# A change to a kernel

A Trainium2 kernel in raw Bass. Each change is traced through the code before it is run; then its result is given, and at the end why.

## The inputs

From the reference program:

~~~python
kernel_name = 'mk_decoder_postln_d1_seqx_r8_88cdb5'
~~~

The reference program's inputs, by name, type and shape:

~~~text
x: float32 [8, 256, 128]
ctx_1024: float32 [8, 512, 128]
L0_attn_ln_gamma: float32 [128]
L0_attn_ln_beta: float32 [128]
L0_attn_w_qkv: float32 [128, 3072]
L0_attn_w_out: float32 [1024, 128]
L0_attn_log_temp: float32 [1]
L0_xattn_Wq: float32 [128, 128]
L0_xattn_bq: float32 [128]
L0_xattn_Wk: float32 [128, 128]
L0_xattn_bk: float32 [128]
L0_xattn_Wv: float32 [128, 128]
L0_xattn_bv: float32 [128]
L0_xattn_ln_gamma: float32 [128]
L0_xattn_ln_beta: float32 [128]
L0_ffn_W1: float32 [512, 128]
L0_ffn_b1: float32 [512]
L0_ffn_W2: float32 [128, 512]
L0_ffn_b2: float32 [128]
~~~

## The kernel

This version passes the check below. Parts that the changes do not touch are left out, as marked.

~~~python
from contextlib import ExitStack
import numpy as np
import concourse.bass as bass
from concourse import mybir
F32, BF16 = mybir.dt.float32, mybir.dt.bfloat16
I16, U16, I32 = mybir.dt.int16, mybir.dt.uint16, mybir.dt.int32
ALU = mybir.AluOpType
ACT = mybir.ActivationFunctionType
AX = mybir.AxisListType
P = 128
B, N, D = 8, 256, 128
S = 512
HEADS, DH = 16, 64
# ... lines 14 to 18 left out
UNIT = 1024
BANK = 512
# ... lines 21 to 33 left out
def head_of(g, pos):
    return 4 * g + 2 * (pos % 2) + pos // 2
def decoder_layer(nc, x, ctx_in, at_g, at_b, w_qkv, w_out, log_temp, x_wq, x_bq, x_wk, x_bk, x_wv,
# ... lines 37 to 39 left out
    with ctx:
# ... lines 41 to 55 left out
        ps = ctx.enter_context(nc.psum_tensor("ps", [P, 8, BANK], F32))
        def sem(name):
            if name not in sems:
                sems[name] = ctx.enter_context(nc.semaphore(name))
            return sems[name]
# ... lines 61 to 69 left out
        gram = at(8, [B, D + 1], F32)
        cs_col = gram[:, :, D]
        xm = at(28, [B, D], F32)
        xbv_rows = at(32, [D], BF16)[0:3 * B]
        xw_n = at(62.5, [3, D], F32)
        w_qkv_i = at(64, [3 * INNER], I16)
        hT_i = at(84, [TOK], I16)
        diag6 = at(88, [6, P], F32)
# ... lines 78 to 80 left out
        abs_t = at(160, [3, UNIT], BF16)
        run_max = at(168, [3, UNIT], BF16)
# ... lines 83 to 129 left out
        ident = sb("ident", [P, P])
# ... lines 131 to 141 left out
        bv_sel = bv_fine[0:B].rearrange("p (b d) -> p b d", d=D)
        fine_ring = [at(184, [2, UNIT], I16), at(188, [2, UNIT], I16),
                     bv_fine[:].bitcast(I16).rearrange("p (u n) -> p u n", n=UNIT)]
        bk_sel = sb("bk_sel", [B, B, D])
        bkv = sb("bkv", [B, 2, D])
# ... lines 147 to 150 left out
        xw_T = sb("xw_T", [P, 2, D])
# ... lines 152 to 193 left out
        QKV_UNITS = 12
# ... lines 195 to 200 left out
        O_RING = 3
# ... lines 202 to 212 left out
        def _(sp):
# ... lines 214 to 219 left out
            sp.dma_start(ctx_sb[:, :, 0:D], ctx_in.rearrange("b (c p) d -> p (b c) d", p=P)).then_inc(sem("ctx_loaded"), 16)
            qk_g = qk.rearrange("p b g s n -> p (b g) s n")
            t_g = t_fine.rearrange("p b g j n -> p (b g) j n")
            def stage_group(phase, grp, slot):
                sp.wait_ge(sem(f"dots_{phase}_unit"), 2 * grp + 2)
                sp.dma_start(stage[:, slot], qk_g[:, grp]).then_inc(sem(f"staged_{phase}{slot}"), 16)
# ... lines 226 to 230 left out
            with sp.Fori(0, B * GROUPS // STAGES - 1) as it:
# ... lines 232 to 273 left out
        def _(pool):
            pl = nc.gpsimd
# ... lines 276 to 280 left out
            pl.memset(ones[:], 1.0)
            pl.memset(ones_b[:], 1.0)
            pl.memset(ones_bf[:], 1.0)
            pl.memset(minus[:], -OFFSET)
            pl.memset(ident[:], 0.0)
            link(pl.memset(mask[:], float(1.0 / np.sqrt(XDH))))
            link(pl.affine_select(out=ident[:], in_=ident[:], compare_op=ALU.not_equal, fill=1.0,
                                  base=0, pattern=[[-1, P]], channel_multiplier=1))
            m3 = mask[:].rearrange("p (h e) -> p h e", h=XHEADS)
            link(pl.affine_select(out=m3, in_=m3, compare_op=ALU.is_ge, fill=0.0, base=0,
                                  pattern=[[-XDH, XHEADS], [0, XDH]], channel_multiplier=1))
            link(pl.affine_select(out=m3, in_=m3, compare_op=ALU.is_ge, fill=0.0, base=XDH - 1,
                                  pattern=[[XDH, XHEADS], [0, XDH]], channel_multiplier=-1))
            pl.memset(col("eps"), EPS)
            pl.memset(col("floor"), FLOOR)
            pl.memset(fine_c[:], FINE)
            pl.memset(s512[:], float(S))
            pl.tensor_scalar(ident_b[:], ident[:], 1.0, 0.0, ALU.mult, ALU.add).then_inc(sem("consts"), 1)
            pl.memset(ctx_sb[:, :, D:D + 1], 1.0).then_inc(sem("ctx_ones"), 1)
            pool.wait_ge(sem("lt_loaded"), 16)
            link(pl.tensor_scalar(col("lt"), lt[:], 88.0, -80.0, ALU.min, ALU.max))
            link(pl.tensor_scalar(k_i[:], col("lt"), float(np.log2(np.e)), 0.0, ALU.mult, ALU.add))
            link(pl.tensor_scalar(col("k"), k_i[:], 1.0, 0.0, ALU.mult, ALU.add))
            hi = 0.693359375
            lo = float(np.log(2.0) - hi)
            link(pl.tensor_scalar(col("khi"), col("k"), -hi, 0.0, ALU.mult, ALU.add))
            link(pl.tensor_tensor(col("r0"), col("lt"), col("khi"), ALU.add))
            link(pl.tensor_scalar(col("klo"), col("k"), -lo, 0.0, ALU.mult, ALU.add))
            link(pl.tensor_tensor(col("r"), col("r0"), col("klo"), ALU.add))
            link(pl.tensor_scalar(col("p"), col("r"), 1.0 / 40320, 1.0 / 5040, ALU.mult, ALU.add))
            for f in (720.0, 120.0, 24.0, 6.0, 2.0, 1.0, 1.0):
                link(pl.tensor_tensor(col("p"), col("p"), col("r"), ALU.mult))
                link(pl.tensor_scalar(col("p"), col("p"), 1.0, 1.0 / f, ALU.mult, ALU.add))
# ... lines 314 to 323 stand in the diff
                link(pl.tensor_scalar(xbv_bf[:, k], rest[:], 1.0, 0.0, ALU.mult, ALU.add))
                ins = pl.tensor_scalar(xbv_parts[:, k], xbv_bf[:, k], 1.0, 0.0, ALU.mult, ALU.add)
                if k < 2:
                    link(ins)
                    link(pl.tensor_tensor(xbv_rest[:], rest[:], xbv_parts[:, k], ALU.subtract))
                    rest = xbv_rest
            ins.then_inc(sem("xbv_parts"), 1)
            pool.sem_inc(sem("fine"), 4)
            def fine_unit(unit):
                grp, u = unit // 2, unit % 2
                slot = grp % FINE_RING
                if u == 0 and grp >= FINE_RING:
                    pool.wait_ge(sem(f"transposed{slot}"), 16 * (grp // FINE_RING))
                pool.wait_ge(sem("row_scale"), unit + 1)
                for pos in range(4):
                    ins = pl.tensor_scalar(fine_ring[slot][:, u, pos * N:(pos + 1) * N],
                                           e_ring[:, unit % 4, pos], r_now[:, unit % 4, pos:pos + 1], FLOOR,
                                           ALU.mult, ALU.add)
                ins.then_inc(sem("fine"), 1)
            for unit in range(B * DOT_UNITS):
                fine_unit(unit)
            def x1_beta(q):
                pool.wait_ge(sem("x1_part"), 4)
                pool.wait_ge(sem("x1_part_act"), 4)
                pl.tensor_tensor(x1b[:, 4 * q:4 * q + 4], x1[:, 4 * q:4 * q + 4],
                                 gb_x[:, 1:2].to_broadcast((P, 4, D)), ALU.add).then_inc(sem("x1b_ready"), 1)
            def gamma_n2(q):
                pool.wait_ge(sem("n2_ready"), q + 1)
                pl.tensor_tensor(t1[:, 4 * q:4 * q + 4], t2[:, 4 * q:4 * q + 4],
                                 gb_x[:, 0:1].to_broadcast((P, 4, D)), ALU.mult).then_inc(sem("n2_scaled"), 1)
            def x2_b2(q):
                pool.wait_ge(sem("x2_ready"), q + 1)
                pool.wait_ge(sem("x2_ready_act"), q + 1)
                pl.tensor_tensor(x2b[:, 4 * q:4 * q + 4], x2[:, 4 * q:4 * q + 4],
# ... lines 358 to 363 left out
            pool.wait_ge(sem("hid_inv"), 1)
            pl.tensor_scalar(hid_i[:, 2], hid[:, 2], col("inv"), 0.0, ALU.mult, ALU.add)\
                .then_inc(sem("hid_i_pool"), 1)
        @block.tensor
        def _(pe):
            te = nc.tensor
            def mm(o_, l_, r_, start=True, stop=True):
                return te.matmul(o_, l_, r_, start=start, stop=stop)
            n_across = [0]
            def across_bf(bank):
                n_across[0] += 1
                pe.wait_ge(sem("diagonals"), n_across[0])
                mm(ps[:, bank, 0:P], ones_bf[:], diag_b[:, 0]).then_inc(sem("across"), 1)
            def across(bank, src, n):
                n_across[0] += 1
                pe.wait_ge(sem("diagonals"), n_across[0])
                for k in range(0, n, 4):
                    m = min(4, n - k)
                    last = mm(ps[:, bank + k // 4, 0:m * P],
                              ones[:], src[:, k:k + m].rearrange("p k n -> p (k n)"))
                last.then_inc(sem("across"), 1)
            pe.wait_ge(sem("consts"), 1)
            across(7, diag6, 2)
            for q in range(4):
                pe.wait_ge(sem("xn_ready"), q + 1)
                pe.wait_ge(sem("xn_act"), q + 1)
                for t in range(4 * q, 4 * q + 4):
                    last = te.transpose(ps[:, t // 4, (t % 4) * P:(t % 4 + 1) * P], xn[:, t], ident[:])
                if q % 2:
# ... lines 393 to 441 stand in the diff
            hT_t = hT_codes.rearrange("p (g k n) -> p g k n", g=GROUPS, k=4)
            def qkv_unit(gi, u, slot):
                for k in range(2):
                    if u < 8:
                        jj, kind, half = u // 4, (u // 2) % 2, u % 2
                        tok = half * UNIT + k * BANK
                        last = mm(ps[:, 2 * slot + k, :], w5[:, kind, gi, jj], hT_codes[:, tok:tok + BANK])
                    else:
                        last = mm(ps[:, 2 * slot + k, :], hT_t[:, gi, u - 8], w_v[:, k * BANK:(k + 1) * BANK])
                return last
            def free_slot(i, u, n, ring, dve, act_sem, dve_sem):
                acts, dves = split(n, dve)
                old = u - ring
                back = 1 if old < 0 else 0
                old %= n
                if old in dves:
                    pe.wait_ge(sem(dve_sem), (i + 1 - back) * len(dves) + rank(old, dves))
                else:
                    pe.wait_ge(sem(act_sem), (i + 1 - back) * len(acts) + rank(old, acts))
            pe.wait_ge(sem("w_codes"), 1)
            pe.wait_ge(sem("hT_codes"), 1)
            first = {1: ("hT_codes", 2), 2: ("w_codes", 2), 8: ("w_codes", 3)}
# ... lines 464 to 469 stand in the diff
                    ctx_work(gi * QKV_UNITS + u)
            pe.sem_inc(sem("dots_max_unit"), 2 * STAGES)
            def kv_main(half):
                mm(ps[:, 6 + half, :], xw_T[:, 0], a1[:, 4 * half:4 * half + 4].rearrange("p b d -> p (b d)"),
                   True, False)
            def kv_bias(half):
                for b in range(4 * half, 4 * half + 4):
                    last = mm(ps[:, 6 + half, (b % 4) * P:(b % 4 + 1) * P], bk_sel[:, b], r2,
                              False, b % 4 == 3)
                last.then_inc(sem("kv_ps"), 1)
            def xm_half(half):
                mm(ps[:, 6 + half, :], xw_n[:, 0], kvm[:, 4 * half:4 * half + 4].rearrange("p b d -> p (b d)"),
                   True, False)
                mm(ps[:, 6 + half, :], ident[:], ident[:].rearrange("p (o d) -> p o d", o=1).to_broadcast((P, 4, D)),
                   False, True).then_inc(sem("xm_ps"), 1)
            def xbv_part(part):
                for b in range(4 * part, 4 * part + 4):
                    last = mm(ps[:, 6, b:b + 1], kvm[:, b], xbq_col[:])
                last.then_inc(sem("xbv_ps"), 1)
            for gi in range(GROUPS):
                for u in range(QKV_UNITS):
                    n = gi * QKV_UNITS + u
                    if n < QKV_RING:
                        free_slot(GROUPS - 1, QKV_UNITS + n, QKV_UNITS, QKV_MAX_RING, QKV_MAX_DVE,
                                  "qkv_max_act", "qkv_max_dve")
                    else:
                        free_slot(gi, u, QKV_UNITS, QKV_RING, QKV_CODE_DVE, "qkv_code_act", "qkv_code_dve")
                    qkv_unit(gi, u, u % QKV_RING).then_inc(sem("qkv_code_unit"), 1)
# ... lines 498 to 523 left out
            def dots_unit(u, slot):
                cq, st = u % 2, stage[:, u // 2]
                for pos in (0, 2, 1, 3):
                    part = slice(DH * (pos // 2), DH * (pos // 2) + DH)
                    last = mm(ps[:, 2 * slot + pos // 2, (pos % 2) * N:(pos % 2 + 1) * N],
                              st[part, pos % 2, cq * P:(cq + 1) * P], st[part, 2 + pos % 2, :])
                return last
            with pe.Fori(0, B) as b:
# ... lines 532 to 539 left out
            te.transpose(ps[0:3 * B, 6, 0:D], xbv_parts[:].rearrange("p k b -> p (k b)"), ident[:])\
                .then_inc(sem("xbv_T_ps"), 1)
            pe.sem_inc(sem("dots_codes_unit"), 2 * STAGES)
            pe.sem_inc(sem("y_ready_u"), 3)
            across_bf(7)
            with pe.Fori(0, B) as b:
# ... lines 546 to 550 left out
            across(0, diag, 1)
# ... lines 552 to 554 left out
            for grp in range(B * GROUPS):
                b, g = grp // GROUPS, grp % GROUPS
                nth = grp // 2
                bank = 2 * (nth % O_RING) + g % 2
                if g % 2 == 0 and nth >= O_RING:
                    pe.wait_ge(sem("o_read"), nth - O_RING + 1)
                pe.wait_ge(sem("t_codes"), grp + 1)
                tc_ = t_codes[grp % 4].rearrange("p (c o m) n -> p c o m n", c=2, o=4)
                for pj in range(2):
                    pair = 2 * g + pj
                    cols = slice(pj * N, (pj + 1) * N)
                    for mc in range(2):
                        mm(ps[:, bank, cols], v_codes[:, 2 * b + mc, pair * P:(pair + 1) * P], minus[:],
                           mc == 0, False)
                    for mc in range(2):
                        for odd in range(2):
                            pos = 2 * odd + pj
                            hd = head_of(g, pos)
                            last = mm(ps[DH * odd:DH * odd + DH, bank, cols],
                                      v_codes[:, 2 * b + mc, hd * DH:(hd + 1) * DH],
                                      tc_[:, :, pos, mc, :], False, mc == 1)
                last.then_inc(sem("av_group"), 1)
                if grp == 6:
                    across(6, diag[:, 1:4], 3)
                if grp == 23:
                    pe.wait_ge(sem("mlp_codes"), 1)
                    b7 = ps[:, 7].bitcast(BF16).rearrange("p (k n) -> p k n", n=P)
                    for k in range(HC):
                        te.transpose(b7[:, k], w1_n[:, k], ident_b[:])
                    for k in range(HC):
                        last = te.transpose(b7[:, 4 + k], w2_n[:, k * P:(k + 1) * P], ident_b[:])
                    last.then_inc(sem("mlp_T_ps"), 1)
# ... lines 587 to 589 left out
            for b in range(B):
                pe.wait_ge(sem("o_codes_odd" if b % 2 else "o_codes"), b // 2 + 1)
                for cq in range(2):
                    t = 2 * b + cq
                    for j in range(8):
                        last = mm(ps[:, t // 4, (t % 4) * P:(t % 4 + 1) * P],
                                  o_codes[:, b, 2, j, cq * P:(cq + 1) * P], w_out_codes[:, j], j == 0, j == 7)
                if b % 2 == 1:
                    last.then_inc(sem("proj_bank"), 1)
            across(4, diag, 1)
            def transpose_x1(q):
                pe.wait_ge(sem("x1_part"), q + 1)
                pe.wait_ge(sem("x1_part_act"), q + 1)
                for t in range(4 * q, 4 * q + 4):
                    last = te.transpose(ps[:, 4 + t // 4, (t % 4) * P:(t % 4 + 1) * P], x1[:, t], ident[:])
                last.then_inc(sem("x1T_ps"), 1)
            def cross_attention(q):
                pe.wait_ge(sem("x1T_ready"), q + 1)
                rows = xbv_again[:, 2 * q:2 * q + 2].rearrange("k b (o d) -> k b o d", o=1)
                mm(ps[:, q].rearrange("p (b o d) -> p b o d", b=2, o=2), ones_b[:],
                   rows.to_broadcast((3, 2, 2, D)), True, False)
                for t in range(4 * q, 4 * q + 4):
                    last = mm(ps[:, t // 4, (t % 4) * P:(t % 4 + 1) * P], x1T[:, t * P:(t + 1) * P],
                              xm_again[:, t // 2], False, t % 4 == 3)
                last.then_inc(sem("att_ps"), 1)
# ... lines 615 to 621 left out
            across(4, diag, 2)
            b67 = ps[:, 6:8].rearrange("p a n -> p (a n)").bitcast(BF16).rearrange("p (k n) -> p k n", n=P)
            for h in range(2):
                pe.wait_ge(sem("x2_codes"), h + 1)
                for t in range(8 * h, 8 * h + 8):
                    last = te.transpose(b67[:, t], x2_c[:, t], ident_b[:])
                last.then_inc(sem("x2T_ps"), 1)
            for u in range(2 * HC):
# ... lines 630 to 633 left out
                    pe.wait_ge(sem("gelu_done"), u - 3)
                for k in range(2):
                    tok = h * UNIT + k * BANK
                    last = mm(ps[:, 2 * (u % 4) + k, :], w1T[:, hc * P:(hc + 1) * P], x2T[:, tok:tok + BANK])
                last.then_inc(sem("hid_ps"), 1)
            across(4, diag, 2)
            pe.wait_ge(sem("hid_codes"), HC)
            for t in range(TILES):
                for k in range(HC):
                    last = mm(ps[:, t // 4, (t % 4) * P:(t % 4 + 1) * P], hid_c[:, k, t * P:(t + 1) * P],
                              w2T[:, k], k == 0, k == HC - 1)
                if t % 4 == 3:
                    last.then_inc(sem("mlp_ps"), 1)
        @block.scalar
        def _(act):
            sc = nc.scalar
            act.dma_start(gbc[:, 0:1], at_g[:, None]).then_inc(sem("gb_loaded"), 16)
            act.dma_start(gbc[:, 1:2], at_b[:, None]).then_inc(sem("gb_loaded"), 16)
            act.dma_start(bkv[:, 0], x_bk[None, :].to_broadcast((B, D))).then_inc(sem("bkv_loaded"), 16)
            act.dma_start(bkv[:, 1], x_bv[None, :].to_broadcast((B, D))).then_inc(sem("bkv_loaded"), 16)
            for k, src in enumerate((x_wq, x_wk, x_wv)):
                act.dma_start(xw_n[:, k], src).then_inc(sem("xw_loaded"), 16)
            act.dma_start(lt[:], log_temp[None, :].to_broadcast((P, 1))).then_inc(sem("lt_loaded"), 16)
            act.dma_start(xbq_col[:], x_bq[:, None]).then_inc(sem("xbq_loaded"), 16)
            act.dma_start(b1_col[:], b1.rearrange("(c p) -> p c", p=P)).then_inc(sem("b1_loaded"), 16)
            def sqrt_of(name):
                act.wait_ge(sem(name + "_var"), 1)
                sc.activation(sd[:], mv[:, :, 1], ACT.Sqrt, bias=col("eps"), scale=1.0)\
                    .then_inc(sem(name + "_sd"), 1)
# ... lines 663 to 672 stand in the diff
                for t in range(4 * q + 2, 4 * q + 4):
                    ins = sc.activation(xn[:, t], x_in[:, t], ACT.Identity, scale=rsd[:, t:t + 1], bias=nmr0[:, t:t + 1])
                ins.then_inc(sem("xn_act"), 1)
            act.wait_ge(sem("gb_codes"), 1)
            for half in range(2):
                act.wait_ge(sem("xnT_ps"), half + 1)
                sc.activation(hT[:, half * UNIT:(half + 1) * UNIT],
# ... lines 680 to 701 stand in the diff
            def qkv_max_units():
                acts, _ = split(QKV_UNITS, QKV_MAX_DVE)
                act.sem_inc(sem("qkv_max_act"), len(acts))
                for gi in range(GROUPS):
                    for k, u in enumerate(acts):
                        n, nth = gi * QKV_UNITS + u, gi * len(acts) + k
# ... lines 708 to 727 stand in the diff
            act.wait_ge(sem("qkv_scale"), 1)
            for gi in range(GROUPS):
                for k, u in enumerate(acts):
                    nth = gi * len(acts) + k
                    act.wait_ge(sem("qkv_code_unit"), gi * QKV_UNITS + u + 1)
                    act.wait_ge(sem("cast_a"), nth + 1)
                    s = 2 * (u % QKV_RING)
                    sc.activation(code_i[:, k % 4], ps[:, s:s + 2].rearrange("p a n -> p (a n)"), ACT.Identity,
                                  scale=col("g_qkv"), bias=col("floor")).then_inc(sem("qkv_code_act"), 1)
                    if nth == 18:
                        act.wait_ge(sem("xm_ps"), 2)
                        sc.activation(xm.rearrange("p b d -> p (b d)"), ps[:, 6:8].rearrange("p a n -> p (a n)"),
                                      ACT.Copy).then_inc(sem("xm_ready"), 1)
                    if nth == 25:
                        act.wait_ge(sem("xbv_ps"), 2)
                        sc.activation(xbv_col[:], ps[:, 6, 0:B], ACT.Copy).then_inc(sem("xbv_ready"), 1)
            act.wait_ge(sem("dots_grow"), 1)
            max_units("dots", DOT_UNITS, B, DOT_MAX_DVE, DOT_RING, col("temp_grow"))
            act.wait_ge(sem("xbv_T_ps"), 1)
            sc.activation(xbv_rows, ps[0:3 * B, 6, 0:D], ACT.Copy).then_inc(sem("xbv_rows"), 1)
            sc.activation(col("warm"), col("eps"), ACT.Exp)
            act.wait_ge(sem("dots_scale"), 1)
            act.sem_inc(sem("exp_done"), 4)
            scale_reg = act.alloc_register("s_dots_bits")
            act.reg_load(scale_reg, col("s_dots")[0:1].bitcast(I32))
            with act.Fori(0, B) as b:
                for u in range(DOT_UNITS):
                    unit = b * DOT_UNITS + u
                    if u % 2 == 0:
                        act.wait_ge(sem("neg_max"), b * 4 + u // 2 + 1)
                    act.wait_ge(sem("fine"), unit + 1)
                    for pos in range(4):
                        ins = sc.activation(e_ring[:, u % 4, pos], y_ring[:, u % 4, pos], ACT.Exp,
                                            scale=scale_reg, bias=neg_max[:, u % 4, pos:pos + 1],
                                            accum_out=row_sums[:, bass.ds(unit * 4 + pos, 1)])
                    ins.then_inc(sem("exp_done"), 1)
            act.wait_ge(sem("fine"), B * DOT_UNITS + 4)
            for nth in range(2 * B):
                bank = 2 * (nth % O_RING)
                src = ps[:, bank:bank + 2].rearrange("p a n -> p (a n)")
                act.wait_ge(sem("av_group"), 2 * nth + 2)
                if nth >= 4:
                    act.wait_ge(sem("o_folded"), max(nth - 4, 1))
                if nth < 2 * B - 1:
                    sc.activation(abs_o[nth % 4], src, ACT.Abs, scale=GROW).then_inc(sem("o_abs"), 1)
                else:
                    act.wait_ge(sem("o_last"), 2)
                sc.activation(o_pair(nth // 4, nth % 4), src, ACT.Copy).then_inc(sem("o_read"), 1)
                if nth == 12:
                    act.wait_ge(sem("mlp_T_ps"), 1)
                    b7 = ps[:, 7].bitcast(BF16)
                    sc.activation(w1T[:], b7[:, 0:HID], ACT.Copy)
                    sc.activation(w2T[:].rearrange("p k n -> p (k n)"), b7[:, HID:2 * HID], ACT.Copy)\
# ... lines 781 to 783 left out
            for bb in range(B // 2):
                sc.activation(o_iv[:, bb, 1], o_fv[:, bb, 1], ACT.Identity, scale=col("g_o"),
                              bias=col("floor")).then_inc(sem("o_i_act"), 1)
            sc.activation(col("warm"), col("eps"), ACT.Sqrt)
            act.wait_ge(sem("proj_scale"), 1)
            for q in range(4):
                sc.activation(p_i[:, 4 * q:4 * q + 4].rearrange("p t d -> p (t d)"), ps[:, q, :],
                              ACT.Identity, scale=col("g_proj"), bias=col("floor")).then_inc(sem("p_i"), 1)
            def sqrt_part(name, q):
                act.wait_ge(ln_sem(name, "var"), ln_count(name, q))
                sc.activation(sd[:, 4 * q:4 * q + 4], mv[:, 4 * q:4 * q + 4, 1], ACT.Sqrt, bias=col("eps"),
                              scale=1.0).then_inc(ln_sem(name, "sd"), 1)
            def x1T_part(q):
                act.wait_ge(sem("x1T_ps"), q + 1)
                sc.activation(x1T[:, q * BANK:(q + 1) * BANK], ps[:, 4 + q, :], ACT.Copy).then_inc(sem("x1T_ready"), 1)
            def norm2(q):
                act.wait_ge(ln_sem("ln2", "shift"), ln_count("ln2", q))
                for t in range(4 * q, 4 * q + 4):
                    ins = sc.activation(t2[:, t], ps[:, t // 4, (t % 4) * P:(t % 4 + 1) * P], ACT.Identity,
                                        scale=rsd[:, t:t + 1], bias=nmr[:, t:t + 1])
                ins.then_inc(sem("n2_ready"), 1)
            def norm_act(name, dst, src, q, done):
                act.wait_ge(ln_sem(name, "shift"), ln_count(name, q))
                for t in range(4 * q + 2, 4 * q + 4):
                    ins = sc.activation(dst[:, t], src[:, t], ACT.Identity, scale=rsd[:, t:t + 1], bias=nmr[:, t:t + 1])
# ... lines 809 to 827 left out
            sc.activation(col("warm"), col("eps"), ACT.Gelu)
            act.wait_ge(sem("x2T_ps"), 2)
            sc.activation(x2T[:, UNIT:], ps[:, 7].bitcast(BF16), ACT.Copy).then_inc(sem("x2T_act"), 1)
            act.wait_ge(sem("b1_loaded"), 16)
            for u in range(2 * HC):
# ... lines 833 to 835 left out
                sc.activation(hid[:, hc, h * UNIT:(h + 1) * UNIT], ps[:, s:s + 2].rearrange("p a n -> p (a n)"),
                              ACT.Gelu, scale=col("s_x2w1"), bias=b1_col[:, hc:hc + 1]).then_inc(sem("gelu_done"), 1)
            sc.activation(col("warm"), col("eps"), ACT.Sqrt)
            act.wait_ge(sem("hid_inv"), 1)
            for hc in (1, 3):
                sc.activation(hid_i[:, hc], hid[:, hc], ACT.Copy, scale=col("inv")).then_inc(sem("hid_i_act"), 1)
# ... lines 842 to 846 left out
        def _(dve):
# ... lines 848 to 859 left out
            def across(vals, n, dg, bank, res, grown=0):
                across_send(vals, n, dg, grown)
                across_take(n, bank, res)
            n_taken = [0]
            def across_send(vals, n, dg, grown=0):
                for k in range(n):
                    ins = ts(dg[:, k], ident[:], vals[:, k:k + 1], GROW if k < grown else 1.0, ALU.mult, ALU.mult)
                ins.then_inc(sem("diagonals"), 1)
            def across_bf(bank):
                ts(diag_b[:, 0], ident_b[:], col("m"), None, ALU.mult).then_inc(sem("diagonals"), 1)
                across_take(1, bank, col("x"))
            def across_take(n, bank, res):
                n_taken[0] += 1
                dve.wait_ge(sem("across"), n_taken[0])
                for k in range(0, n, 4):
                    m = min(4, n - k)
                    ins = ve.tensor_reduce(res[:, k:k + m],
                                           ps[:, bank + k // 4, 0:m * P].rearrange("p (k n) -> p k n", n=P),
# ... lines 878 to 894 left out
            across_send(m6, 2, diag6, 2)
# ... lines 896 to 907 left out
            ts(col("beta"), gb_i[:, 1:2], s4[:, 1:2], None, ALU.mult).then_inc(sem("gb_codes"), 1)
# ... lines 909 to 933 left out
            link(ts(m6[:, 3:4], d_max[:, 0:1], d_max[:, 1:2], None, ALU.max))
            across(m6[:, 2:4], 2, diag6[:, 2:4], 7, x6[:, 2:4], 2)
            scale_of(x6[:, 2:4], 2, s4[:, 2:4], i4[:, 2:4], done="wh_scale")
            def h_codes(half):
                cols = slice(half * UNIT, (half + 1) * UNIT)
                ts(hT_i[:, cols], hT[:, cols], i4[:, 3:4], FLOOR, ALU.mult, ALU.add).then_inc(sem("hT_i"), 1)
                dve.wait_ge(sem("hT_i"), half + 1)
                ve.tensor_copy(hT_codes[:, cols], hT_i[:, cols]).then_inc(sem("hT_codes"), 1)
            def w_piece(k):
                dve.wait_ge(sem("w_qkv_i"), k + 1)
                ve.tensor_copy(w_codes[:, k * INNER:(k + 1) * INNER], w_qkv_i[:, k * INNER:(k + 1) * INNER])\
                    .then_inc(sem("w_codes"), 1)
            h_codes(0)
            w_piece(0)
            h_codes(1)
            w_piece(1)
            link(ts(col("s_hw"), s4[:, 3:4], s4[:, 2:3], None, ALU.mult))
            ts(col("k_hw"), col("s_hw"), HALF_RANGE, None, ALU.mult)
            w_piece(2)
            def temperature():
                dve.wait_ge(sem("temp_raw"), 1)
                link(ts(col("t4096"), col("temp_raw"), 4096.0, None, ALU.mult))
                link(ve.tensor_copy(ci[:, 0:1], col("t4096")))
                link(ve.tensor_copy(col("tn"), ci[:, 0:1]))
                link(ve.tensor_tensor(col("over"), col("tn"), col("t4096"), ALU.is_gt))
                link(ve.tensor_tensor(col("tn"), col("tn"), col("over"), ALU.subtract))
                link(ts(col("temp"), col("tn"), 1.0 / 4096, None, ALU.mult))
                ts(col("temp_grow"), col("temp"), GROW, None, ALU.mult).then_inc(sem("dots_grow"), 1)
            EARLY = 1
# ... lines 963 to 969 stand in the diff
                for u in dves:
                    order.remove(u)
                    order.insert(u - EARLY, u)
                for i in range(iters):
                    for u in order:
                        s = 2 * (u % ring)
                        if u in dves:
                            nth = i * len(dves) + dves.index(u)
                            dve.wait_ge(sem(f"{phase}_max_unit"), i * n + u + 1 + prime)
                            absmax(d_max[:, nth:nth + 1],
                                   ps[:, s:s + 2].rearrange("p a n -> p (a n)")).then_inc(sem(f"{phase}_max_dve"), 1)
# ... lines 981 to 987 stand in the diff
                                .then_inc(sem(f"{phase}_folded"), 1)
                k = (total - 1) % 3
                others = [j for j in range(3) if j != k]
                dve.wait_ge(sem(f"{phase}_folded"), total + 2)
                for j in others:
                    link(ve.tensor_tensor(run_max[:, k], run_max[:, k], run_max[:, j], ALU.max))
                dve.wait_ge(sem(f"{phase}_max_dve"), (iters + 1) * len(dves))
                link(ve.tensor_reduce(col("md"), d_max[:, 0:iters * len(dves)], AX.X, ALU.max))
                link(ts(cb[:, 0:1], col("md"), grow, None, ALU.mult))
                dve.wait_ge(sem(f"{phase}_max_act"), len(acts) + total)
# ... lines 998 to 1011 stand in the diff
                ve.tensor_tensor(kvm[:, 4 * half:4 * half + 4],
                                 ps[:, 6 + half].rearrange("p (b d) -> p b d", d=D),
                                 mask[:].rearrange("p (o d) -> p o d", o=1).to_broadcast((P, 4, D)),
                                 ALU.mult).then_inc(sem("kv_ready"), 1)
# ... lines 1016 to 1021 stand in the diff
                if u in dves:
                    k = dves.index(u)
                    dve.wait_ge(sem("qkv_code_dve"), (gi + 1) * len(dves) + k + 1)
                    src = code_i[:, 4 + k]
                else:
                    k = acts.index(u)
                    dve.wait_ge(sem("qkv_code_act"), (gi + 1) * len(acts) + k + 1)
                    src = code_i[:, k % 4]
                if u < 8:
                    jj, kind, half = u // 4, (u // 2) % 2, u % 2
                    ins = ve.tensor_copy(qk_h[:, half, :, gi, 2 * kind + jj], src.rearrange("p (b n) -> p b n", n=N))
                else:
                    ins = ve.tensor_copy(v_g[:, gi, u - 8], src)
                if u in acts:
                    ins.then_inc(sem("cast_a"), 1)
                else:
                    ins.then_inc(sem("cast_v"), 1)
            for gi in range(GROUPS):
                for u in range(QKV_UNITS):
                    if gi * QKV_UNITS + u in (11, 15):
                        kv_mask((gi * QKV_UNITS + u) // 15)
                    if u in dves:
                        dve.wait_ge(sem("qkv_code_unit"), gi * QKV_UNITS + u + 1)
                        s = 2 * (u % QKV_RING)
                        ts(code_i[:, 4 + dves.index(u)], ps[:, s:s + 2].rearrange("p a n -> p (a n)"),
                           col("g_qkv"), FLOOR, ALU.mult, ALU.add).then_inc(sem("qkv_code_dve"), 1)
# ... lines 1048 to 1054 stand in the diff
            scale_of(col("x"), 1, col("s_dots"), col("i_dots"), factor=col("k_qq"))
            link(ts(col("g_dots"), col("s_qq"), col("temp"), col("i_dots"), ALU.mult, ALU.mult))
            ts(col("ns_dots"), col("s_dots"), -1.0, None, ALU.mult).then_inc(sem("dots_scale"), 1)
            dve.wait_ge(sem("dots_scale"), 1)
            link(ts(col("shift"), col("g_dots"), 1.0e-30, None, ALU.max))
            link(ve.reciprocal(col("shift"), col("shift")))
            for k in range(2):
                ins = ts(shift[:, k * P:(k + 1) * P], ones[:], col("shift"), FLOOR, ALU.mult, ALU.mult)
            link(ins)
            dve.wait_ge(sem("xbv_rows"), 1)
            dve.sem_inc(sem("y_ready_u"), 1)
            def codes(unit, half, k, heads):
                slot = 2 * half + k
                for pos in heads:
                    ins = ve.tensor_tensor_reduce(
                        y_ring[:, slot, pos], ps[:, 2 * slot + pos // 2, (pos % 2) * N:(pos % 2 + 1) * N], shift,
                        col("g_dots"), -3.0e38, ALU.add, ALU.max, row_max[:, half, 4 * k + pos:4 * k + pos + 1])
                if heads[-1] == 3:
                    ins.then_inc(sem("y_ready_u"), 1)
            def row_reciprocal(grp, half):
                dve.wait_ge(sem("exp_done"), 2 * grp + 6)
                ve.reciprocal(row_inv[:, half], row_sums[:, 8 * grp:8 * grp + 8]).then_inc(sem("row_inv"), 1)
            def row_scale(grp, half):
                dve.wait_ge(sem("row_inv"), grp + 1)
                ts(r_now[:, 2 * half:2 * half + 2].rearrange("p u h -> p (u h)"), row_inv[:, half], FINE, None,
                   ALU.mult).then_inc(sem("row_scale"), 2)
            def step(grp, half, new, old):
                dve.wait_ge(sem("y_ready_u"), 2 * grp + 6)
                if new:
# ... lines 1084 to 1115 left out
            across(col("m"), 1, diag, 0, col("x"), 1)
# ... lines 1117 to 1121 left out
            def late_weights(grp):
# ... lines 1123 to 1134 left out
                if grp == 13:
                    for last in range(B * GROUPS - FINE_RING, B * GROUPS):
                        dve.wait_ge(sem(f"transposed{last % FINE_RING}"), 16 + 16 * (last // FINE_RING))
# ... lines 1138 to 1151 left out
            def fold_o(nth):
                dve.wait_ge(sem("o_abs"), nth + 1)
                if nth == 0:
                    return
                if nth > 1:
                    dve.wait_ge(sem("o_folded"), nth - 1)
                ve.tensor_tensor(run_o[:, 0], abs_o[0] if nth == 1 else run_o[:, 0], abs_o[nth % 4], ALU.max)\
# ... lines 1159 to 1207 left out
            across(col("m"), 1, diag, 4, col("x"), 1)
# ... lines 1209 to 1296 left out
            def affine(name, src_max, bank, s_out):
                across(src_max, 2, diag, bank, x2c[:])
# ... lines 1299 to 1316 left out
            for u in range(2 * HC):
                dve.wait_ge(sem("gelu_done"), u + 1)
                part = hid[:, u // 2, (u % 2) * UNIT:(u % 2 + 1) * UNIT]
                ve.tensor_reduce(m8[:, 0, u:u + 1], part, AX.X, ALU.max)
                ins = ve.tensor_reduce(m8[:, 1, u:u + 1], part, AX.X, ALU.min, negate=True)
# ... lines 1322 to 1371 left out
~~~

## The check

Each version is built for the chip and then run in the instruction-level simulator with its race detector on. The run must end, and the outputs must be finite and agree with the reference within bounds. A version can fail by a data race, a semaphore race, a deadlock, NaN or inf, wrong values, a read of memory that it has not written, or a refusal by the build. The simulator fills memory that was never written with NaN and refuses most reads of bytes that still belong to an earlier tile.

## Change 1, to the kernel above

~~~diff
--- before.py
+++ after.py
@@ -314,10 +314,6 @@
             link(pl.tensor_scalar(k_i[:], col("k"), 128.0, 127.0 * 128, ALU.mult, ALU.add))
             link(pl.tensor_scalar(col("2k"), k_i[:].bitcast(BF16), 1.0, 0.0, ALU.mult, ALU.add))
             pl.tensor_tensor(col("temp_raw"), col("p"), col("2k"), ALU.mult).then_inc(sem("temp_raw"), 1)
-            pool.wait_ge(sem("gb_codes"), 1)
-            pl.memset(run_max, 0.0).then_inc(sem("run_max_zero"), 1)
-            pool.wait_ge(sem("qkv_scale"), 1)
-            pl.memset(run_max, 0.0).then_inc(sem("run_max_zero"), 1)
             pool.wait_ge(sem("xbv_ready"), 1)
             rest = xbv_col
             for k in range(3):
@@ -393,49 +389,46 @@
                     last.then_inc(sem("xnT_ps"), 1)
             pe.wait_ge(sem("xw_loaded"), 48)
             for k in range(2):
-                last = te.transpose(ps[:, 6, k * P:(k + 1) * P], xw_n[:, 1 + k], ident[:])
+                last = te.transpose(ps[:, 7, (2 + k) * P:(3 + k) * P], xw_n[:, 1 + k], ident[:])
             last.then_inc(sem("xw_T_ps"), 1)
-            across(7, diag6[:, 2:4], 2)
-            def gram_half(b, part):
-                bank, pos = (6, 7, 6)[b // 3], b % 3
-                for k in range(2 * part, 2 * part + 2):
+            def gram_of(b):
+                bank, pos = 4 + b // 3, b % 3
+                for k in range(4):
                     last = mm(ps[:, bank, pos * (D + 1):(pos + 1) * (D + 1)], ctx_sb[:, 4 * b + k, 0:D],
                               ctx_sb[:, 4 * b + k], k == 0, k == 3)
-                if part == 1 and b in (2, 5, 7):
+                if b in (2, 5, 7):
                     last.then_inc(sem("gram_ps"), 1)
+            pe.wait_ge(sem("ctx_ones"), 1)
+            pe.wait_ge(sem("ctx_loaded"), 16)
+            for b in range(4):
+                gram_of(b)
+            pe.wait_ge(sem("xw_T"), 1)
+            across(7, diag6[:, 2:4], 2)
+            for b in range(4, B):
+                gram_of(b)
             def sums_of_ctx():
                 te.transpose(ps[0:B, 7, 0:D], cs_col, ident[:])
                 mm(ps[0:B, 7, D:2 * D], cs_col, xw_T[:, 1], True, False)
                 mm(ps[0:B, 7, D:2 * D], s512[:], bkv[0:1, 1], False, True).then_inc(sem("cs_r2_ps"), 1)
-            def a1_main(half):
-                for b in range(4 * half, 4 * half + 4):
-                    mm(ps[:, 6 + half, (b % 4) * P:(b % 4 + 1) * P], gram[:, b, 0:D], xw_T[:, 1], b % 4 == 0, False)
+            def a1_main(half, b):
+                mm(ps[:, 6 + half, b * P:(b + 1) * P], gram[:, 4 * half + b, 0:D], xw_T[:, 1], b == 0, False)
             def a1_bias(half):
                 mm(ps[:, 6 + half, :], cs_T, bv_sel[:, 4 * half:4 * half + 4].rearrange("p b d -> p (b d)"),
                    False, True).then_inc(sem("a1_ps"), 1)
             def ctx_work(n):
-                if n == 6:
-                    pe.wait_ge(sem("ctx_loaded"), 16)
-                    pe.wait_ge(sem("ctx_ones"), 1)
-                    pe.wait_ge(sem("xw_T"), 1)
                 if n == 12:
                     pe.wait_ge(sem("wh_scale"), 1)
-                if n == 18:
-                    pe.wait_ge(sem("gram_ready"), 1)
-                if 6 <= n < 22:
-                    gram_half((n - 6) // 2, n % 2)
-                if n == 27:
                     pe.wait_ge(sem("gram_ready"), 3)
-                    pe.wait_ge(sem("bias_rows"), 1)
+                    pe.wait_ge(sem("bias_rows"), 3)
                     sums_of_ctx()
-                if n == 28:
-                    a1_main(0)
-                if n == 31:
+                if n in (15, 16, 17, 18):
+                    a1_main(0, n - 15)
+                if n == 21:
                     pe.wait_ge(sem("cs_r2"), 1)
                     a1_bias(0)
-                if n == 32:
-                    a1_main(1)
-                if n == 34:
+                if n in (24, 25, 26, 27):
+                    a1_main(1, n - 24)
+                if n == 30:
                     a1_bias(1)
             w5 = w_codes.rearrange("p (s g j c) -> p s g j c", s=3, g=GROUPS, j=2)
             w_v = w_codes[:, 2 * INNER:3 * INNER]
@@ -464,6 +457,8 @@
             for gi in range(GROUPS):
                 for u in range(QKV_UNITS):
                     free_slot(gi, u, QKV_UNITS, QKV_MAX_RING, QKV_MAX_DVE, "qkv_max_act", "qkv_max_dve")
+                    if gi == 0 and u == 2:
+                        pe.wait_ge(sem("gram_ready"), 2)
                     if gi == 0 and u in first:
                         pe.wait_ge(sem(first[u][0]), first[u][1])
                     qkv_unit(gi, u, u % QKV_MAX_RING).then_inc(sem("qkv_max_unit"), 1)
@@ -663,10 +658,12 @@
             act.wait_ge(sem("consts"), 1)
             sc.activation(col("warm"), col("eps"), ACT.Sqrt)
             act.wait_ge(sem("bkv_loaded"), 32)
-            for b in range(B):
-                sc.activation(bv_sel[:, b], bkv[:, 1], ACT.Copy, scale=ident[0:B, b:b + 1])
-                ins = sc.activation(bk_sel[:, b], bkv[:, 0], ACT.Copy, scale=ident[0:B, b:b + 1])
-            ins.then_inc(sem("bias_rows"), 1)
+            def bias_rows(first, end):
+                for b in range(first, end):
+                    sc.activation(bv_sel[:, b], bkv[:, 1], ACT.Copy, scale=ident[0:B, b:b + 1])
+                    ins = sc.activation(bk_sel[:, b], bkv[:, 0], ACT.Copy, scale=ident[0:B, b:b + 1])
+                ins.then_inc(sem("bias_rows"), 1)
+            bias_rows(0, 4)
             sqrt_of("ln0")
             act.wait_ge(sem("ln0_shift"), 1)
             for q in range(4):
@@ -680,22 +677,30 @@
                               ps[:, 2 * half:2 * half + 2].rearrange("p a n -> p (a n)"), ACT.Identity,
                               bias=col("beta"), scale=col("gamma")).then_inc(sem("hT_ready"), 1)
             act.wait_ge(sem("xw_T_ps"), 1)
-            sc.activation(xw_T[:].rearrange("p k n -> p (k n)"), ps[:, 6, 0:2 * P], ACT.Copy).then_inc(sem("xw_T"), 1)
+            sc.activation(xw_T[:].rearrange("p k n -> p (k n)"), ps[:, 7, 2 * P:4 * P], ACT.Copy).then_inc(sem("xw_T"), 1)
+            def gram_eviction(part):
+                b0, nb = 3 * part, (3, 3, 2)[part]
+                act.wait_ge(sem("gram_ps"), part + 1)
+                sc.activation(gram[:, b0:b0 + nb].rearrange("p b d -> p (b d)"), ps[:, 4 + part, 0:nb * (D + 1)],
+                              ACT.Copy).then_inc(sem("gram_ready"), 1)
+            bias_rows(4, 6)
+            gram_eviction(0)
             act.wait_ge(sem("wh_scale"), 1)
             for k in range(3):
+                if k == 2:
+                    gram_eviction(1)
                 sc.activation(w_qkv_i[:, k * INNER:(k + 1) * INNER], w_qkv_f[:, k * INNER:(k + 1) * INNER], ACT.Copy,
                               scale=i4[:, 2:3]).then_inc(sem("w_qkv_i"), 1)
             def ctx_evictions(n):
-                for part, at_n, bank, b0, nb in ((0, 13, 6, 0, 3), (1, 20, 7, 3, 3), (2, 24, 6, 6, 2)):
-                    if n == at_n:
-                        act.wait_ge(sem("gram_ps"), part + 1)
-                        sc.activation(gram[:, b0:b0 + nb].rearrange("p b d -> p (b d)"), ps[:, bank, 0:nb * (D + 1)],
-                                      ACT.Copy).then_inc(sem("gram_ready"), 1)
-                if n == 28:
+                if n == 1:
+                    gram_eviction(2)
+                if n == 6:
+                    bias_rows(6, 8)
+                if n == 14:
                     act.wait_ge(sem("cs_r2_ps"), 1)
                     sc.activation(cs_r2[:].rearrange("p k d -> p (k d)"), ps[0:B, 7, 0:2 * D], ACT.Copy)\
                         .then_inc(sem("cs_r2"), 1)
-                if n == 37:
+                if n == 32:
                     act.wait_ge(sem("a1_ps"), 2)
                     sc.activation(a1.rearrange("p b d -> p (b d)"), ps[:, 6:8].rearrange("p a n -> p (a n)"),
                                   ACT.Copy).then_inc(sem("a1_ready"), 1)
@@ -708,20 +713,25 @@
                         act.wait_ge(sem("qkv_max_unit"), n + 1)
                         act.wait_ge(sem("qkv_folded"), nth + 1)
                         s = 2 * (u % QKV_MAX_RING)
-                        sc.activation(abs_t[:, nth % 3], ps[:, s:s + 2].rearrange("p a n -> p (a n)"),
+                        sc.activation(run_max[:, nth] if nth < 3 else abs_t[:, nth % 3],
+                                      ps[:, s:s + 2].rearrange("p a n -> p (a n)"),
                                       ACT.Abs, scale=GROW).then_inc(sem("qkv_max_act"), 1)
                         ctx_evictions(n)
             def max_units(phase, n, iters, dve, ring, scale):
                 acts, _ = split(n, dve)
                 act.sem_inc(sem(f"{phase}_max_act"), len(acts))
                 prime = 2 * STAGES if phase == "dots" else 0
-                with act.Fori(0, iters) as i:
+                def batch(i, first):
                     for k, u in enumerate(acts):
                         act.wait_ge(sem(f"{phase}_max_unit"), i * n + u + 1 + prime)
                         act.wait_ge(sem(f"{phase}_folded"), i * len(acts) + k + 1)
                         s = 2 * (u % ring)
-                        sc.activation(abs_t[:, k % 3], ps[:, s:s + 2].rearrange("p a n -> p (a n)"),
+                        sc.activation(run_max[:, k] if first and k < 3 else abs_t[:, k % 3],
+                                      ps[:, s:s + 2].rearrange("p a n -> p (a n)"),
                                       ACT.Abs, scale=scale).then_inc(sem(f"{phase}_max_act"), 1)
+                batch(0, True)
+                with act.Fori(0, iters - 1) as i:
+                    batch(i + 1, False)
             qkv_max_units()
             acts, _ = split(QKV_UNITS, QKV_CODE_DVE)
             act.sem_inc(sem("qkv_code_act"), len(acts))
@@ -963,7 +973,7 @@
             def max_pass(phase, n, iters, dve_units, ring, grow):
                 acts, dves = split(n, dve_units)
                 dve.sem_inc(sem(f"{phase}_max_dve"), len(dves))
-                dve.sem_inc(sem(f"{phase}_folded"), 3)
+                dve.sem_inc(sem(f"{phase}_folded"), 6)
                 prime = 2 * STAGES if phase == "dots" else 0
                 total = iters * len(acts)
                 order = list(range(n))
@@ -981,7 +991,7 @@
                             continue
                         nth = i * len(acts) + acts.index(u)
                         k = nth % 3
-                        if nth < total - 1:
+                        if 3 <= nth < total - 1:
                             dve.wait_ge(sem(f"{phase}_max_act"), len(acts) + nth + 1)
                             dve.wait_ge(sem(f"{phase}_folded"), nth + 1)
                             ve.tensor_tensor(run_max[:, k], run_max[:, k], abs_t[:, k], ALU.max)\
@@ -998,14 +1008,12 @@
                 link(ve.tensor_tensor(run_max[:, k], run_max[:, k], abs_t[:, k], ALU.max))
                 link(ve.tensor_reduce(col("m"), run_max[:, k], AX.X, ALU.max))
                 link(ts(col("m"), cb[:, 0:1], col("m"), None, ALU.max))
-            dve.wait_ge(sem("run_max_zero"), 1)
             max_pass("qkv", QKV_UNITS, GROUPS, QKV_MAX_DVE, QKV_MAX_RING, GROW)
             across_bf(7)
             scale_of(col("x"), 1, col("s_qkv"), col("i_qkv"), factor=col("k_hw"))
             ts(col("g_qkv"), col("s_hw"), col("i_qkv"), None, ALU.mult).then_inc(sem("qkv_scale"), 1)
             link(ts(col("s_qq"), col("s_qkv"), col("s_qkv"), None, ALU.mult))
             ts(col("k_qq"), col("s_qq"), HALF_RANGE, None, ALU.mult)
-            temperature()
             dve.wait_ge(sem("qkv_scale"), 1)
             def kv_mask(half):
                 dve.wait_ge(sem("kv_ps"), half + 1)
@@ -1016,6 +1024,7 @@
             acts, dves = split(QKV_UNITS, QKV_CODE_DVE)
             dve.sem_inc(sem("qkv_code_dve"), len(dves))
             dve.sem_inc(sem("cast_a"), 4)
+            temperature()
             qk_h = qk.rearrange("p (f b) g s n -> p f b g s n", f=2)
             v_g = v_codes.rearrange("p (g k) n -> p g k n", k=4)
             def cast_unit(gi, u):
@@ -1048,7 +1057,6 @@
                     if u:
                         cast_unit(gi, u - 1)
                 cast_unit(gi, QKV_UNITS - 1)
-            dve.wait_ge(sem("run_max_zero"), 2)
             dve.wait_ge(sem("dots_grow"), 1)
             max_pass("dots", DOT_UNITS, B, DOT_MAX_DVE, DOT_RING, col("temp_grow"))
             across_bf(7)
~~~

### Trace

1. The hunks, in order.
- Pool: both `pl.memset(run_max, 0.0)` go, with the waits on `gb_codes` and `qkv_scale` and the `run_max_zero` increments.
- PE: the `xw_n` transposes move from bank 6 to bank 7, columns 256..511. `gram_of(b)` writes banks 4, 5, 6 before the QKV pass; b = 0..3 precede `across(7, ...)`, b = 4..7 follow it. `ctx_work` is re-timed to n = 12, 15..18, 21, 24..27, 30.
- PE max loop: a new `gram_ready >= 2` wait at gi 0, u 2.
- ACT: `bias_rows` is split into (0,4), (4,6), (6,8), three increments.
- ACT: `xw_T` is read from bank 7; `gram_eviction` reads bank 4 + part; evictions at n = 1, 6, 14, 32.
- ACT max units: the first three `Abs` results go to `run_max`; the dots loop peels batch 0.
- DVE: `folded` is primed with 6; folds run for `3 <= nth`.
- DVE: the `run_max_zero` waits go; `temperature()` moves a few lines later.

2. Bank 7 early. `across(7, diag6, 2)` writes columns 0..255 and DVE reads them in `across_take`. The transposes now write columns 256..511 of the same bank. The Trainium skill (PSUM — Partial Sum Buffer) states that a PE write and a read by another engine in one bank and quadrant collide even at disjoint columns. Is the DVE read over first? The transposes follow `pe.wait_ge(sem("xn_ready"), q + 1)` for q = 3. The position of `across_take` for that call is in lines left out. On the printed lines `gb_codes` comes after `across_send(m6, 2, ...)`, but the PE does not wait on it before the transposes. This stays open.
ACT's read of `ps[:, 7, 2P:4P]` waits on `xw_T_ps`; the next PE write to bank 7 is behind `pe.wait_ge(sem("xw_T"), 1)`, which closes that side.

3. Gram banks. Each group is 129 columns; three give 387 of 512. b = 0..2 go to bank 4, 3..5 to bank 5, 6..7 to bank 6. Each group's four matmuls finish before the next `start`, so no open group loses its bits. `gram_ps` reaches 1, 2, 3 at b = 2, 5, 7, on the matmul itself. The `xn` transposes use banks `t // 4` = 0..3 only. `gram_eviction(0)` reads bank 4 while the PE writes 5 or 6: different banks. The QKV unit u = 2 writes banks 4 and 5 (slot 2) only after `gram_ready >= 2`. The value of `QKV_MAX_RING` is left out; the old code used banks 6, 7 for ctx work in this pass, which fits a ring of 3.

4. Deadlock in the prologue? ACT order: `xw_T`, `bias_rows(4, 6)`, `gram_eviction(0)` (needs b = 2, issued before the PE's `xw_T` wait), `wh_scale`, pieces 0 and 1, `gram_eviction(1)`, piece 2. `wh_scale` needs the second `across`, which the PE issues after `xw_T` and `diagonals` 2, with no dependence on later ACT work. `gram_ps >= 2` needs b = 5, issued straight after that. No cycle forms here.

5. `ctx_work(12)` waits on `gram_ready >= 3` and `bias_rows >= 3`. These come from `ctx_evictions(1)` and `(6)`, which run only if units 1 and 6 belong to `acts`; likewise n = 14 (u = 2) and n = 32 (u = 8). `QKV_MAX_DVE` is left out. The old points 13, 20, 24, 28, 37 give u = 1, 8, 0, 4, 1 in `acts`, which covers n = 1 and 32; u = 2 and 6 are not settled by printed lines. Given membership: ACT at n = 14 waits on `cs_r2_ps`, issued at n = 12; PE at n = 21 waits on `cs_r2`; ACT at n = 32 waits on `a1_ps >= 2`, issued at n = 30. All point backwards.

6. Banks 6 and 7 in `ctx_work`. `sums_of_ctx` writes bank 7 after `wh_scale` (DVE's take of the second `across` precedes it) and `gram_ready >= 3`. `a1_main(0, ·)` writes bank 6 at n = 15..18, after `gram_eviction(2)` read it (count 3). Meanwhile ACT reads bank 7, another bank. `a1_main(1, ·)` writes bank 7 at n = 24, after `cs_r2 >= 1` at n = 21. `start` only on b == 0 clears the bank; b = 1..3 overwrite cleared columns; `a1_bias` adds over all 512. The QKV units in between touch banks 0..5. `gram[:, 4 * half + b]` keeps the old indices. `bv_sel` rows are complete at `bias_rows` 3.

7. Same-value waits. `bias_rows` is raised only by ACT and waited at its final value 3; `gram_ready` at 2 and 3, all from one ACT stream. Each wait has one meaning.

8. The `folded` count, QKV phase. Prime 6; the fold of nth ≥ 3 raises it to nth + 4 (fold 3 gives 7). ACT waits `nth + 1`: nth 0..5 pass on the prime (0..2 write `run_max`, 3..5 write `abs_t[0..2]` for the first time). nth = 6 overwrites `abs_t[0]` and needs 7, fold 3 done. DVE fold nth waits `max_act >= len(acts) + nth + 1`, which covers ACT's write of `run_max[k]` at nth − 3, and `folded >= nth + 1`, which is fold nth − 3 on the same k (fold 6 needs 7). Last fold total − 2 gives total + 2, equal to `wait_ge(folded, total + 2)`. The counts agree.

9. Removed waits. The QKV memset waited on `gb_codes` before writing `run_max` at 168. ACT itself waits on `gb_codes` before `hT`, earlier than its first `Abs`, so that order is kept. What else aliases 168 is left out. The dots memset waited on `qkv_scale`; ACT waits on `qkv_scale` before the code pass, and DVE raises it after its last linked read of `run_max`. The first dots write to `run_max` is therefore ordered.

10. Dots phase. Batch 0 is static with i = 0; `Fori(0, iters - 1)` with `i + 1` covers batches 1..7. ACT's slot `k % 3` versus DVE's `nth % 3` is unchanged. `first and k < 3` matches `3 <= nth` provided `len(acts) >= 3`; that count is left out, and the old slot rule already needs a multiple of 3. `Abs` writes bf16 to SBUF as before, and max over non-negative values without the zero seed is the same.

11. A wait met before the prime? ACT's `folded >= 1` is met only by DVE's `sem_inc(..., 6)`, which precedes all folds; formerly the prime followed `run_max_zero`, now it simply issues earlier. ACT's first write still waits on `max_unit`.

12. `temperature()` now follows the primes of `qkv_code_dve` and `cast_a`. It waits on `temp_raw` from Pool, which needs only `lt_loaded`. `dots_grow` is still raised before both its waits. `ident` reads in the later `bias_rows` calls follow `consts`.

13. Weighing. No printed line shows a certain fault. Possible ones, in order of meeting: a bank 7 conflict between the first `across_take` and the moved transposes (step 2), resting on unprinted DVE order; a deadlock if unit 2 or 6 is a DVE unit (step 5). The riskiest new access that can be traced is the QKV write to banks 4 and 5 over the Gram results, closed by `pe.wait_ge(sem("gram_ready"), 2)`. The forecast is a pass.

Verdict before the run: it passes the check (chance of passing: 66 in 100).

### Result

The version passed the check. It also gave the right result on a Trainium2 chip.

## Why change 1 passed

A near version failed with a data race:

~~~text
PsumBankConflict: PSUM bank conflict (core 0): PE WRITE(ps) and the earlier Activation READ(ps) both use PSUM bank 7, partitions 0-31, and nothing orders them: the earlier instruction is Activation instruction #31 and engine PE is only synchronized with Activation instructions through #30.
Prior Instruction I-2136 : ACT Activation wait:S[xw_T_ps]>=1 out=[dt.float32@xw_T_set:[[256, 128], [1, 256]]] in=[dt.float32@ps_set+3840:[[4096, 128], [1, 256]], 0, 1, 0] func=ActivationFunctionType.Copy  update:S[xw_T]++1
[cut]
~~~

From that version to this one:

~~~diff
--- before.py
+++ after.py
@@ -403,4 +403,5 @@
             for b in range(4):
                 gram_of(b)
+            pe.wait_ge(sem("xw_T"), 1)
             across(7, diag6[:, 2:4], 2)
             for b in range(4, B):
@@ -417,5 +418,4 @@
             def ctx_work(n):
                 if n == 12:
-                    pe.wait_ge(sem("xw_T"), 1)
                     pe.wait_ge(sem("wh_scale"), 1)
                     pe.wait_ge(sem("gram_ready"), 3)
~~~

The change moves the `xw_n` transposes into `ps[:, 7, (2 + k) * P:(3 + k) * P]`, columns 256..511 of bank 7. ACT evicts them with `ps[:, 7, 2 * P:4 * P]` and raises `xw_T`. The next PE write to that bank is `across(7, diag6[:, 2:4], 2)`, columns 0..255.

The deciding rule: a PE write and another engine's read of one bank × quadrant must be ordered, even at disjoint columns. The Trainium skill (PSUM — Partial Sum Buffer) states it, and the message reports a breach of it. The line `pe.wait_ge(sem("xw_T"), 1)`, directly before that `across`, supplies the order.

In the near version that wait stood in `ctx_work` at `n == 12`, after the `across`. The message names the read: I-2136, waiting on `xw_T_ps`, `in=ps_set+3840` (7 × 512 + 256), updating `xw_T`. It is Activation #31, and the PE was synchronized only through #30. The write is cut from the message; it is likely the matmul of that `across`, whose own wait on `diagonals` comes from DVE and does not cover ACT's copy.

Before the change the copy read bank 6, and the wait at `n == 6` preceded the Gram writes there.

The trace in hindsight. A slip in step 1: at n = 6 `ctx_evictions` runs `bias_rows(6, 8)`, which is not an eviction. Step 2 decided it: it names `pe.wait_ge(sem("xw_T"), 1)` as ordering ACT's bank 7 read before the next PE write. Step 13 ranked the bank 4 and 5 overwrite as riskiest, where the near run points at bank 7.

The result settles the open doubts: the first `across_take` against the moved transposes raised no conflict in the simulator (step 2); `bias_rows(6, 8)` at n = 6 and the eviction at n = 14 run (step 5); the `run_max` seeding holds (steps 9, 10). Steps 2, 3, 5, 9 and 10 rested on left-out lines: DVE order, `QKV_MAX_RING`, `QKV_MAX_DVE`, the aliases of `run_max`, `len(acts)`.

To carry over. When a PE result and its eviction move into a PSUM bank that another PE write also uses, find the next PE write to that bank in program order, whatever its columns, and check that a wait that covers the eviction, such as the one on the eviction's semaphore, stands before it.
